# A change to a kernel

A Trainium2 kernel in Tile for eight cores. Each change is traced through the code before it is run; then its result is given, and at the end why.

## The inputs

From the reference program:

~~~python
kernel_name = 'mk_prb_d1_jaxref_r8_9a3f7e'
_drawn_inputs = setup_float32
def setup_float32(seed: int=0):
    np.random.seed(seed)
    _w = jnp.asarray
    def _L0_attn_setup():
        import jax, jax.numpy as jnp
        import numpy as np
        B, S, E, H = (4, 256, 128, 16)
        D = E // H
        def _split_heads(x):
            b, s, _ = x.shape
            return x.reshape(b, s, H, D).transpose(0, 2, 1, 3)
        key = jax.random.key(0)
        ks = jax.random.split(key, 6)
        scale = 1.0 / np.sqrt(E)
        return {'inputs': jax.random.normal(ks[0], (B, S, E), dtype=jnp.float32), 'Wq': jax.random.normal(ks[1], (E, E), dtype=jnp.float32) * scale, 'bq': jnp.zeros((E,), dtype=jnp.float32), 'Wk': jax.random.normal(ks[2], (E, E), dtype=jnp.float32) * scale, 'bk': jnp.zeros((E,), dtype=jnp.float32), 'Wv': jax.random.normal(ks[3], (E, E), dtype=jnp.float32) * scale, 'bv': jnp.zeros((E,), dtype=jnp.float32), 'Wo': jax.random.normal(ks[4], (E, E), dtype=jnp.float32) * scale, 'bo': jnp.zeros((E,), dtype=jnp.float32)}
    _L0_attn_in = _L0_attn_setup()
    def _L0_ffn_setup():
        import jax, jax.numpy as jnp
        import numpy as np
        TOP_K = 2
        key = jax.random.key(0)
        k0, k1, k2, k3, k4 = jax.random.split(key, 5)
        B, S, D, H, E = (4, 256, 128, 256, 8)
        x = jax.random.normal(k0, (B, S, D), dtype=jnp.float32)
        router_w = jax.random.normal(k1, (E, D), dtype=jnp.float32) * D ** (-0.5)
        w_gate = jax.random.normal(k2, (E, D, H), dtype=jnp.float32) * D ** (-0.5)
        w_up = jax.random.normal(k3, (E, D, H), dtype=jnp.float32) * D ** (-0.5)
        w_down = jax.random.normal(k4, (E, H, D), dtype=jnp.float32) * H ** (-0.5)
        return {'x': x, 'router_w': router_w, 'w_gate': w_gate, 'w_up': w_up, 'w_down': w_down}
    _L0_ffn_in = _L0_ffn_setup()
    _d = {'L0_attn_inputs': _L0_attn_in['inputs'], 'L0_attn_Wq': _L0_attn_in['Wq'], 'L0_attn_bq': _L0_attn_in['bq'], 'L0_attn_Wk': _L0_attn_in['Wk'], 'L0_attn_bk': _L0_attn_in['bk'], 'L0_attn_Wv': _L0_attn_in['Wv'], 'L0_attn_bv': _L0_attn_in['bv'], 'L0_attn_Wo': _L0_attn_in['Wo'], 'L0_attn_bo': _L0_attn_in['bo'], 'L0_ffn_router_w': _L0_ffn_in['router_w'], 'L0_ffn_w_gate': _L0_ffn_in['w_gate'], 'L0_ffn_w_up': _L0_ffn_in['w_up'], 'L0_ffn_w_down': _L0_ffn_in['w_down']}
    _x0 = _d['L0_attn_inputs']
    _d['L0_attn_inputs'] = jax.random.normal(jax.random.fold_in(jax.random.key(0), 1), (4, 1024, 128), dtype=_x0.dtype)
    del _x0
    return _d
def setup_float32(seed=0):
    import zlib
    import numpy as np
    out = dict(_drawn_inputs(seed))
    spreads = {'L0_attn_bq': (0.0, 0.8),
     'L0_attn_bk': (0.0, 0.8),
     'L0_attn_bv': (0.0, 0.1),
     'L0_attn_bo': (0.0, 0.1)}
    factors = {}
    for name, (base, spread) in spreads.items():
        noise = np.random.default_rng([zlib.crc32(name.encode()), seed]).standard_normal(out[name].shape)
        drawn = base * np.exp(spread * noise) if base else spread * noise
        out[name] = jnp.asarray(drawn.astype(out[name].dtype))
    for name, factor in factors.items():
        out[name] = (out[name] * factor).astype(out[name].dtype)
    return out
def setup_inputs():
    return {k: jnp.asarray(v).astype(jnp.bfloat16) for k, v in setup_float32(0).items()}
~~~

## The kernel

This version passes the check below.

~~~python
from itertools import zip_longest
import concourse.bass as bass
from concourse import mybir
from concourse.libnrt import (
    PhysicalAddress,
    get_dma_mask_from_physical,
    logical_to_physical_core_id,
)
F32 = mybir.dt.float32
BF16 = mybir.dt.bfloat16
I32 = mybir.dt.int32
ALU = mybir.AluOpType
ACT = mybir.ActivationFunctionType
AX = mybir.AxisListType
SAFE_SCORE = 70.0
def input_shard_spec():
    return {"L0_attn_inputs": (("core_a", "core_b"), "hbm", None)}
def _constants(nc, cp):
    ident = cp.tile([128, 128], BF16, name="ident")
    nc.gpsimd.memset(ident[:], 1.0)
    nc.gpsimd.affine_select(
        out=ident[:], in_=ident[:], compare_op=ALU.is_equal, fill=0.0,
        base=0, pattern=[[-1, 128]], channel_multiplier=1,
    )
    scr = cp.tile([128, 2], F32, name="scr")
    nc.gpsimd.memset(scr[:], 1e-5)
    vext = cp.tile([128, 8, 16, 9], BF16, name="vext")
    nc.gpsimd.memset(vext[:, :, :, 8:9], 1.0)
    recv = cp.tile([128, 8, 512], BF16, name="recv")
    nc.gpsimd.memset(recv[:, 1:8].bitcast(F32), 0.0)
    xnTo = cp.tile([128, 512], BF16, name="xnTo")
    return ident, scr, vext, recv, xnTo
def kernel(tc, ins, outs):
    nc = tc.nc
    out = outs[0]
    x_in = ins["L0_attn_inputs"]
    Wq, Wk, Wv, Wo = (ins["L0_attn_" + n] for n in ("Wq", "Wk", "Wv", "Wo"))
    bq, bk, bv, bo = (ins["L0_attn_" + n] for n in ("bq", "bk", "bv", "bo"))
    rw, wg, wu, wd = (ins["L0_ffn_" + n] for n in ("router_w", "w_gate", "w_up", "w_down"))
    PE, DVE, POOL, SP, ACTE = (
        mybir.EngineType.PE,
        mybir.EngineType.DVE,
        mybir.EngineType.Pool,
        mybir.EngineType.SP,
        mybir.EngineType.Activation,
    )
    INV = 1.0 / (8.0**0.5)
    with (
        tc.sbuf_pool(name="const", bufs=1) as cp,
        tc.sbuf_pool(name="pp", bufs=4) as ppool,
        tc.sbuf_pool(name="hp", bufs=3) as hpool,
        tc.psum_pool(name="ps", bufs=1) as ps,
        tc.psum_pool(name="pw", bufs=1) as pw,
        tc.psum_pool(name="po", bufs=1) as po,
        tc.manual_schedule(),
        tc.collective(
            replica_groups=[list(range(8))],
            shared_outs=[(consts := _constants(nc, cp))[3][:], consts[4][:]], sems=4,
        ) as cc,
    ):
        ident, scr, vext, recv, xnTo = consts
        xs = cp.tile([128, 4, 128], BF16, name="xs")
        x_rows = x_in[0].rearrange("(p j) d -> p j d", j=4)
        nc.sync.dma_start(out=xs[:, 0:2], in_=x_rows[:, 0:2])
        nc.sync.dma_start(out=xs[:, 2:4], in_=x_rows[:, 2:4])
        wqk = cp.tile([128, 2, 128], BF16, name="wqk")
        wg_sb = cp.tile([128, 8, 256], BF16, name="wg_sb")
        nc.sync.dma_start(out=wg_sb[:, 0:4], in_=wg[0:4].rearrange("e d h -> d e h"))
        nc.sync.dma_start(out=wqk[:, 1], in_=Wk[:, :])
        nc.sync.dma_start(out=wqk[:, 0], in_=Wq[:, :])
        bqk = cp.tile([128, 2], BF16, name="bqk")
        nc.sync.dma_start(out=bqk[:, 0:1], in_=bq[:].unsqueeze(1))
        nc.sync.dma_start(out=bqk[:, 1:2], in_=bk[:].unsqueeze(1))
        rw_sb = cp.tile([8, 128], BF16, name="rw_sb")
        nc.sync.dma_start(out=rw_sb[:], in_=rw[:, :])
        nc.sync.dma_start(out=wg_sb[:, 4:8], in_=wg[4:8].rearrange("e d h -> d e h"))
        wvo = cp.tile([128, 2, 128], BF16, name="wvo")
        nc.sync.dma_start(out=wvo[:, 0], in_=Wv[:, :])
        bvo_bc = cp.tile([128, 2, 128], BF16, name="bvo_bc")
        nc.sync.dma_start(out=bvo_bc[:, 0], in_=bv[:].unsqueeze(0).to_broadcast([128, 128]))
        wu_sb = cp.tile([128, 8, 256], BF16, name="wu_sb")
        nc.sync.dma_start(out=bvo_bc[:, 1], in_=bo[:].unsqueeze(0).to_broadcast([128, 128]))
        wd_sb = cp.tile([128, 8, 2, 128], BF16, name="wd_sb")
        ones = cp.tile([128, 512], BF16, name="ones")
        nc.vector.memset(ones[:], 1.0)
        bcol = cp.tile([128, 2], F32, name="bcol")
        nc.scalar.activation(scr[:, 0:1], scr[:, 1:2], ACT.Sqrt)
        idv = ident[:].rearrange("p (g s d) -> p s g d", g=4, s=4)
        km = cp.tile([128, 4], F32, name="km")
        nc.vector.tensor_reduce(out=km[:], in_=idv, axis=AX.XY, op=ALU.add)
        kone = cp.tile([128, 5], F32, name="kone")
        nc.vector.tensor_reduce(out=kone[:, 0:4], in_=idv[:, :, :, 0], axis=AX.X, op=ALU.add)
        nc.vector.tensor_copy(out=kone[:, 4:5], in_=kone[:, 0:1])
        qm = cp.tile([128, 4], F32, name="qm")
        nc.vector.tensor_scalar(
            out=qm[:], in0=kone[:, 1:5], scalar1=-1.0, scalar2=1.0, op0=ALU.mult, op1=ALU.add
        )
        blk = cp.tile([128, 16], F32, name="blk")
        nc.vector.tensor_reduce(
            out=blk[:], in_=ident[:].rearrange("p (h d) -> p h d", d=8), axis=AX.X, op=ALU.add
        )
        warm = ps.tile([128, 2, 512], F32, name="warm", offset=8192)
        for i in range(54):
            nc.tensor.matmul(warm[:, i % 2, 0:64], lhsT=ones[:, 0:128], rhs=ones[:, 0:64], start=True, stop=True)
        stats = cp.tile([128, 4, 6], F32, name="stats")
        mv = cp.tile([128, 4, 2], F32, name="mv")
        rstd = cp.tile([128, 4], F32, name="rstd")
        std = cp.tile([128, 4], F32, name="std")
        xn = cp.tile([128, 4, 128], BF16, name="xn")
        xnTm = cp.tile([128, 512], BF16, name="xnTm")
        xnT = (xnTm, xnTo)
        def ln_stats(a, b):
            for j in range(a, b):
                nc.vector.bn_stats(out=stats[:, j], in_=xs[:, j])
            for j in range(a, b):
                nc.vector.bn_aggr(out=mv[:, j], in_=stats[:, j])
            nc.scalar.activation(std[:, a:b], mv[:, a:b, 1], ACT.Sqrt, bias=scr[:, 1:2])
        def ln_apply(j):
            nc.vector.tensor_scalar(
                out=xn[:, j], in0=xs[:, j], scalar1=mv[:, j, 0:1], scalar2=rstd[:, j : j + 1],
                op0=ALU.subtract, op1=ALU.mult,
            )
        qc = cp.tile([128, 512], BF16, name="qc")
        kc = cp.tile([128, 2, 512], BF16, name="kc")
        qT = cp.tile([128, 4, 512], BF16, name="qT")
        kT = cp.tile([128, 4, 2, 512], BF16, name="kT")
        tg = cp.tile([128, 16, 512], F32, name="tg")
        def xtrans(js, pool, tag):
            tp = pool.tile([128, len(js), 128], BF16, name="tp", tag=tag)
            for i, j in enumerate(js):
                nc.tensor.transpose(tp[:, i], xn[:, j], ident[:])
            return tp
        def proj(i, h, pool, tag):
            w = pool.tile([128, 512], F32, name="w", tag=tag)
            nc.tensor.matmul(w[:], lhsT=wqk[:, i], rhs=xnT[h][:], start=True, stop=True)
            return w
        def wgate(c):
            return wg_sb[:, c // 2, (c % 2) * 128 : (c % 2 + 1) * 128]
        def gate_tanh(c0, nc_, t0, nt, r):
            gp = ps.tile([128, nc_, nt], F32, name="gp", offset=4096 * r)
            for c in range(c0, c0 + nc_):
                nc.tensor.matmul(
                    gp[:, c - c0], lhsT=wgate(c), rhs=xnTm[:, t0 : t0 + nt], start=True, stop=True,
                )
            nc.scalar.activation(tg[:, c0 : c0 + nc_, t0 : t0 + nt], gp[:], ACT.Tanh, scale=0.5)
        def kset(s, h):
            nc.gpsimd.tensor_scalar(
                out=kT[:, s, h], in0=kc[:, h], scalar1=km[:, s : s + 1], scalar2=kone[:, s + 1 : s + 2],
                op0=ALU.mult, op1=ALU.add,
            )
        def qset(s):
            nc.gpsimd.tensor_scalar(
                out=qT[:, s], in0=qc[:], scalar1=qm[:, s : s + 1], scalar2=0.0, op0=ALU.mult, op1=ALU.add
            )
        def bias(dst, w, i, a):
            nc.vector.tensor_scalar(
                out=dst, in0=w[:], scalar1=bcol[:, i : i + 1], scalar2=0.0, op0=ALU.add, op1=ALU.max,
                accum_out=am[:, 0, a : a + 1],
            )
        def lowest(src, a):
            nc.vector.tensor_scalar(
                out=junk[:], in0=src, scalar1=-1.0, scalar2=0.0, op0=ALU.mult, op1=ALU.max,
                accum_out=am[:, 1, a : a + 1],
            )
        def arms():
            for arm in tc.SwitchCoreId([POOL], n=128):
                base = arm.logical - arm.logical % 8
                yield arm, arm.logical % 8, [
                    logical_to_physical_core_id(base + k, arm.node_id_4) % 128 for k in range(8)
                ]
        def swap():
            for arm, r, phys in arms():
                to = PhysicalAddress.from_phys(phys[r ^ 1], node_id=arm.node_id_4)
                cc.remote_dma(
                    xnTo[:], xnTm[:], remote_sem=cc.sems[3], pid=to.pnc, routing_id=to.rid,
                    dma_engine_mask=get_dma_mask_from_physical(phys[r], phys[r ^ 1]),
                )
                cc.wait_entry_barrier(synchronizes=[recv[:], xnTo[:]])
                cc.wait_inc(
                    cc.sems[3], get_dma_mask_from_physical(phys[r ^ 1], phys[r]).bit_count(), acquire=[xnTo[:]]
                )
        def flat(t):
            return t[:].rearrange("p j t -> p (j t)")
        xmT = cp.tile([128, 4, 128], BF16, name="xmT")
        rwT = cp.tile([128, 8], BF16, name="rwT")
        lgc = cp.tile([128, 5, 8], F32, name="lgc")
        lg = cp.tile([128, 4, 8], F32, name="lg")
        mw = cp.tile([128, 4, 8], F32, name="mw")
        mx8 = cp.tile([128, 4, 8], F32, name="mx8")
        rep = cp.tile([128, 4, 8], F32, name="rep")
        sel = cp.tile([128, 4, 8], F32, name="sel")
        th = cp.tile([128, 4, 8], F32, name="th")
        gs = cp.tile([128, 4], F32, name="gs")
        gate = cp.tile([128, 4, 8], BF16, name="gate")
        am = cp.tile([128, 3, 3], F32, name="am")
        junk = cp.tile([128, 512], BF16, name="junk")
        pr = cp.tile([128, 1], F32, name="pr")
        bmax = cp.tile([1, 1], F32, name="bmax")
        okf = cp.tile([1, 1], I32, name="okf")
        def match(j):
            nc.vector.match_replace(out=rep[:, j], in_to_replace=mx8[:, j], in_values=lg[:, j], imm_value=-3.0e38)
        ln_stats(0, 2)
        ln_stats(2, 4)
        nc.gpsimd.tensor_copy(out=bcol[:], in_=bqk[:])
        nc.scalar.activation(scr[:, 0:1], scr[:, 1:2], ACT.Exp)
        nc.vector.reciprocal(rstd[:, 0:2], std[:, 0:2])
        ln_apply(0)
        ln_apply(1)
        nc.vector.reciprocal(rstd[:, 2:4], std[:, 2:4])
        tr = ps.tile([128, 4, 128], BF16, name="tr", offset=0)
        for j in range(4):
            nc.tensor.transpose(tr[:, j], xs[:, j], ident[:])
        ta = xtrans((0, 1), pw, "w")
        ln_apply(2)
        nc.vector.tensor_copy(out=xnTm[:, 0:256], in_=flat(ta))
        ln_apply(3)
        gate_tanh(0, 4, 0, 256, 1)
        tb = xtrans((2, 3), po, "o")
        gate_tanh(4, 4, 0, 256, 2)
        nc.vector.tensor_copy(out=xnTm[:, 256:512], in_=flat(tb))
        nc.vector.tensor_copy(out=xmT[:], in_=tr[:])
        swap()
        ko = proj(1, 0, po, "o")
        cq = proj(0, 0, pw, "w")
        gate_tanh(0, 4, 256, 256, 0)
        bias(kc[:, 0], ko, 1, 1)
        bias(qc[:], cq, 0, 0)
        tw = pw.tile([128, 8], BF16, name="tw", tag="w")
        nc.tensor.transpose(tw[:], rw_sb[:], ident[0:8, 0:8])
        gate_tanh(4, 4, 256, 256, 1)
        nc.scalar.dma_start(out=wu_sb[:], in_=wu[:].rearrange("e d h -> d e h"))
        gate_tanh(8, 2, 0, 512, 2)
        ko = proj(1, 1, po, "o")
        nc.vector.tensor_copy(out=rwT[:], in_=tw[:])
        gate_tanh(10, 2, 0, 512, 0)
        nc.scalar.dma_start(out=wd_sb[:], in_=wd[:].rearrange("e (c p) d -> p e c d", p=128))
        w = pw.tile([128, 5, 8], F32, name="w", tag="w")
        for j in range(4):
            nc.tensor.matmul(w[:, j], lhsT=xmT[:, j], rhs=rwT[:], start=True, stop=True)
        nc.tensor.matmul(w[:, 4], lhsT=ones[:, 0:128], rhs=rwT[:], start=True, stop=True)
        bias(kc[:, 1], ko, 1, 2)
        lowest(kc[:, 0], 1)
        lowest(qc[:], 0)
        lowest(kc[:, 1], 2)
        nc.vector.tensor_tensor(out=am[:, 2], in0=am[:, 0], in1=am[:, 1], op=ALU.max)
        nc.vector.scalar_tensor_tensor(
            out=pr[:], in0=am[:, 2, 1:2], scalar=am[:, 2, 2:3], in1=am[:, 2, 0:1], op0=ALU.max, op1=ALU.mult
        )
        nc.scalar.dma_start(out=wvo[:, 1], in_=Wo[:, :])
        gate_tanh(12, 2, 0, 512, 1)
        gate_tanh(14, 2, 0, 512, 2)
        kset(0, 0)
        qset(0)
        kset(0, 1)
        kset(1, 0)
        qset(1)
        kset(1, 1)
        for s in range(2, 4):
            kset(s, 0)
            qset(s)
            kset(s, 1)
        def churn(at, n):
            nc.tensor.matmul(
                at[:, 0:n], lhsT=ones[:, 0:128], rhs=ones[:, 0:n], start=True, stop=True, skip_group_check=True
            )
        def vproj(h):
            w = (po if h else pw).tile([128, 512], F32, name="w", tag="o" if h else "w")
            for _ in range(3 * h):
                churn(w, 512)
            for j in range(4):
                nc.tensor.matmul(
                    w[:, j * 128 : (j + 1) * 128], lhsT=xnT[h][:, j * 128 : (j + 1) * 128], rhs=wvo[:, 0],
                    start=True, stop=True,
                )
            return w
        bd_ps = po.tile([1, 16], F32, name="bd_ps", tag="o")
        nc.tensor.matmul(bd_ps[:], lhsT=pr[:], rhs=blk[:], start=True, stop=True)
        nc.vector.reduce_max(out=bmax[:], in_=bd_ps[:], axis=AX.X)
        nc.vector.tensor_scalar(out=okf[:], in0=bmax[:], scalar1=SAFE_SCORE / INV, scalar2=None, op0=ALU.is_le)
        nc.vector.tensor_copy(out=lgc[:], in_=w[:])
        nc.vector.tensor_tensor(
            out=mw[:], in0=mv[:, :, 0].unsqueeze(2).to_broadcast([128, 4, 8]),
            in1=lgc[:, 4].unsqueeze(1).to_broadcast([128, 4, 8]), op=ALU.mult,
        )
        nc.vector.tensor_tensor(out=lg[:], in0=lgc[:, 0:4], in1=mw[:], op=ALU.subtract)
        nc.vector.tensor_tensor(
            out=lg[:], in0=lg[:], in1=rstd[:].unsqueeze(2).to_broadcast([128, 4, 8]), op=ALU.mult
        )
        nc.scalar.activation(th[:], lg[:], ACT.Tanh, scale=0.5)
        def vbias(h, w):
            nc.vector.tensor_tensor(
                out=vext[:, 4 * h : 4 * h + 4, :, 0:8],
                in0=w[:].rearrange("p (b h d) -> p b h d", h=16, d=8),
                in1=bvo_bc[:, 0].rearrange("p (h d) -> p h d", d=8).unsqueeze(1).to_broadcast([128, 4, 16, 8]),
                op=ALU.add,
            )
        gT = cp.tile([8, 512], BF16, name="gT")
        gD = nc.dram_tensor("gD", [8, 512], BF16)
        gB = cp.tile([128, 8, 512], BF16, name="gB")
        xge = cp.tile([128, 8, 512], BF16, name="xge")
        xbo = cp.tile([128, 4, 128], F32, name="xbo")
        def gate_bc():
            w = pw.tile([128, 512], F32, name="w", tag="w")
            w = w[0:8]
            for j in range(4):
                nc.tensor.matmul(
                    w[:, j * 128 : (j + 1) * 128], lhsT=gate[:, j], rhs=ident[:], start=True, stop=True
                )
            nc.vector.tensor_copy(out=gT[:], in_=w)
            nc.sync.dma_start(out=gD[:], in_=gT[:])
            for e in range(0, 8, 4):
                nc.sync.dma_start(
                    out=gB[:, e : e + 4], in_=gD[e : e + 4].unsqueeze(0).to_broadcast([128, 4, 512])
                )
            for e in range(8):
                scale_x(e)
            nc.gpsimd.tensor_tensor(
                out=xbo[:], in0=xs[:], in1=bvo_bc[:, 1].unsqueeze(1).to_broadcast([128, 4, 128]), op=ALU.add
            )
        def scale_x(e):
            nc.gpsimd.tensor_tensor(out=xge[:, e], in0=gB[:, e], in1=xnTm[:], op=ALU.mult)
        hT = cp.tile([128, 16, 512], BF16, name="hT")
        def gm(c):
            w = pw.tile([128, 512], F32, name="w", tag="w")
            nc.tensor.matmul(w[:], lhsT=wgate(c), rhs=xnTm[:], start=True, stop=True)
            nc.vector.scalar_tensor_tensor(
                out=hT[:, c], in0=tg[:, c], scalar=1.0, in1=w[:], op0=ALU.add, op1=ALU.mult
            )
        def up(c):
            w = pw.tile([128, 512], F32, name="w", tag="w")
            nc.tensor.matmul(
                w[:], lhsT=wu_sb[:, c // 2, (c % 2) * 128 : (c % 2 + 1) * 128], rhs=xge[:, c // 2],
                start=True, stop=True,
            )
            nc.vector.tensor_tensor(out=hT[:, c], in0=hT[:, c], in1=w[:], op=ALU.mult)
        res = cp.tile([128, 2, 128], F32, name="res")
        accs = []
        def down_mm(out, j, c, start, stop):
            nc.tensor.matmul(
                out, lhsT=hT[:, c, j * 128 : (j + 1) * 128], rhs=wd_sb[:, c // 2, c % 2],
                start=start, stop=stop, skip_group_check=True,
            )
        def down(j, c, start=False):
            if start:
                accs.append(pw.tile([128, 4, 128], F32, name="acc", tag="w"))
            down_mm(accs[0][:, j], j, c, start, False)
        def beside(p):
            return o_ps[p][:, 288:416].unsqueeze(1) if p == 0 else o_ps[p][:, 256:512].rearrange(
                "p (j d) -> p j d", j=2
            )
        def down_o(p, c):
            for i, j in enumerate(((0,), (2, 3))[p]):
                down_mm(beside(p)[:, i], j, c, False, False)
        def down_o_end(p):
            x = xbo[:, (0, 2)[p] : (1, 4)[p]]
            nc.vector.tensor_tensor(out=x, in0=beside(p), in1=x, op=ALU.add)
        pieces = [(slice(0, 2), slice(0, 128)), (slice(2, 4), slice(0, 64)), (slice(2, 4), slice(64, 128))]
        sizes = [256, 128, 128]
        banks = [
            [(p, s, kb, g) for kb in range(k0, k0 + 512 // sizes[p])]
            for p in range(3) for s in range(4) for k0 in range(0, 8, 512 // sizes[p]) for g in range(4)
        ]
        steps = [banks[i : i + 3] for i in range(0, len(banks), 3)]
        NS = len(steps)
        o_ps = {}
        outb = cp.tile([128, 4, 128], BF16, name="outb")
        at = cp.tile([128, 4, 16, 8], BF16, name="at")
        atT = cp.tile([128, 4, 128], BF16, name="atT")
        def scores(k, st=None, extra=0):
            st = st or ps.tile([128, len(steps[k]), 512], F32, name="st", offset=6144 * (k % 2))
            if extra > 0:
                churn(st[:, 0], min(extra, 512))
            for items in zip_longest(*([(u, i, it) for i, it in enumerate(bank)] for u, bank in enumerate(steps[k]))):
                for u, i, (p, s, kb, g) in filter(None, items):
                    tiles, rows = pieces[p]
                    nc.tensor.matmul(
                        st[:, u, i * sizes[p] : (i + 1) * sizes[p]].rearrange("p (j r) -> p j r", j=2),
                        lhsT=kT[32 * g : 32 * g + 32, s, kb // 4, (kb % 4) * 128 : (kb % 4 + 1) * 128],
                        rhs=qT[32 * g : 32 * g + 32, s].rearrange("p (j r) -> p j r", j=4)[:, tiles, rows],
                        start=True, stop=True,
                    )
            return st
        busy = ps.tile([128, 512], F32, name="busy", offset=0)
        for _ in range(3):
            churn(busy, 512)
        ahead_st = [scores(0), ps.tile([128, 3, 512], F32, name="st", offset=6144)]
        ok = nc.values_load(okf[0:1, 0:1], engines=[PE, DVE], min_val=0, max_val=1)
        with tc.If(ok == 0, preferred_fallthrough_block=False):
            for j in range(4):
                nm = hpool.tile([128, 4, 4, 32], BF16, name="nm")
                nc.vector.memset(nm[:], 0.0)
                for h in range(16):
                    g, s = divmod(h, 4)
                    r = 8 * ((s + 1) % 4)
                    sc = ahead_st[h % 2][:, 0:2]
                    for kk in range(2):
                        nc.tensor.matmul(
                            sc[:, kk],
                            lhsT=qT[32 * g : 32 * g + 32, s, j * 128 : (j + 1) * 128],
                            rhs=kT[32 * g : 32 * g + 32, s, kk],
                            start=True, stop=True,
                        )
                    nc.vector.tensor_reduce(
                        out=nm[:, s, g, r : r + 1], in_=sc, axis=AX.XY, op=ALU.max, negate=True,
                    )
                nt = ahead_st[1][:, 2, 0:256].bitcast(BF16).rearrange("p (s t) -> p s t", s=4)
                for s in range(4):
                    nc.tensor.transpose(nt[:, s], nm[:, s].rearrange("p g c -> p (g c)"), ident[:])
                nc.vector.tensor_tensor(
                    out=qT[:, :, j * 128 : (j + 1) * 128], in0=qT[:, :, j * 128 : (j + 1) * 128],
                    in1=nt, op=ALU.add,
                )
            scores(0, ahead_st[0])
        scores(1, ahead_st[1])
        def last_of_two(s, kb, g):
            return s % 2 and kb == 7 and g == 3
        def pvmul(p, s, kb, g, pt):
            nj, j0 = sizes[p] // 128, (0, 2, 3)[p]
            fresh = p not in o_ps
            if fresh:
                o_ps[p] = po.tile([128, 512], F32, name="o_ps", tag="o")
            o4 = o_ps[p][:, 0 : 144 * nj].rearrange("p (j h d) -> p j h d", j=nj, h=16)
            h = 4 * g + s
            for j in range(nj):
                nc.tensor.matmul(
                    o4[:, j, h], lhsT=pt[:, j * 128 : (j + 1) * 128], rhs=vext[:, kb, h],
                    start=fresh, stop=(s == 3 and kb == 7 and g == 3 and j == nj - 1),
                    skip_group_check=True,
                )
                fresh = False
            if last_of_two(s, kb, g):
                o = o_ps[p][:, 0 : 144 * nj].rearrange("p (x f t d) -> p x f t d", f=2, t=2, d=9)[:, :, s // 2]
                a = at[:, j0 : j0 + nj].rearrange("p j h d -> p (j h d)").rearrange(
                    "p (x f t d) -> p x f t d", f=2, t=2, d=8
                )[:, :, s // 2]
                rl = hpool.tile([128, 4 * nj, 2, 1], F32, name="rl")
                nc.vector.reciprocal(rl[:], o[:, :, :, 8:9])
                nc.vector.tensor_tensor(
                    out=a, in0=o[:, :, :, 0:8], in1=rl[:].to_broadcast([128, 4 * nj, 2, 8]), op=ALU.mult
                )
                if p < 2 and s == 3:
                    down_o_end(p)
        def attr(p):
            j0, nj = (0, 2, 3)[p], sizes[p] // 128
            atp = pw.tile([128, nj, 128], BF16, name="atp", tag="w")
            for j in range(nj):
                nc.tensor.transpose(atp[:, j], at[:, j0 + j].rearrange("p h d -> p (h d)"), ident[:])
            nc.vector.tensor_copy(out=atT[:, j0 : j0 + nj], in_=atp[:])
        def finish(p):
            tiles, rows = pieces[p]
            q0, n = (0, 256, 384)[p], sizes[p] // 2
            aT = atT[:].rearrange("p j t -> p (j t)")
            acc = accs[0][rows, tiles]
            for j in range(2):
                nc.tensor.matmul(
                    acc[:, j], lhsT=aT[:, q0 + j * n : q0 + (j + 1) * n], rhs=wvo[:, 1],
                    start=False, stop=False, skip_group_check=True,
                )
            nc.vector.tensor_tensor(out=outb[rows, tiles], in0=acc, in1=xbo[rows, tiles], op=ALU.add)
        rhl = cp.tile([128, 2, 2, 128], BF16, name="rhl")
        def split():
            tiles, rows = pieces[2]
            nc.vector.tensor_tensor(out=res[rows], in0=accs[0][rows, tiles], in1=xbo[rows, tiles], op=ALU.add)
            nc.vector.tensor_copy(out=rhl[rows, 0], in_=res[rows])
            nc.vector.tensor_tensor(out=rhl[rows, 1], in0=res[rows], in1=rhl[rows, 0], op=ALU.subtract)
        def finish_base():
            rows = pieces[2][1]
            last = [ps.tile([128, 128], F32, name="last", offset=4096 + 2048 * j) for j in range(2)]
            for j in range(2):
                for i in range(2):
                    nc.tensor.matmul(
                        last[j][rows], lhsT=ident[rows, rows], rhs=rhl[rows, i, j], start=i == 0, stop=False
                    )
            return last
        def finish_last(last):
            rows = pieces[2][1]
            aT = atT[:].rearrange("p j t -> p (j t)")
            for j in range(2):
                nc.tensor.matmul(
                    last[j][rows], lhsT=aT[:, 384 + j * 64 : 448 + j * 64], rhs=wvo[:, 1],
                    start=False, stop=True,
                )
            nc.vector.tensor_copy(out=outb[rows, 2], in_=last[0][rows])
            nc.scalar.copy(out=outb[rows, 3], in_=last[1][rows])
        ov = out[:].rearrange("b (h p j) d -> p (b h) (j d)", h=2, p=128, j=4)
        def gather(p):
            tiles, rows = pieces[p]
            cols = slice(tiles.start * 128, tiles.stop * 128)
            mine = outb[:].rearrange("p j d -> p (j d)")[rows, cols]
            nc.sync.dma_start(out=ov[rows, 0, cols], in_=mine)
            for arm, r, phys in arms():
                masks = [get_dma_mask_from_physical(phys[k], phys[0]) for k in range(8)]
                if r == 0:
                    cc.wait_inc(
                        cc.sems[p], sum(m.bit_count() for m in masks[1:]), acquire=[recv[rows, :, cols]]
                    )
                else:
                    to = PhysicalAddress.from_phys(phys[0], node_id=arm.node_id_4)
                    cc.remote_dma(
                        recv[rows, r, cols], mine,
                        remote_sem=cc.sems[p], pid=to.pnc, routing_id=to.rid, dma_engine_mask=masks[r],
                    )
            cuts = (64, 112, 128) if p == 2 else (rows.start, rows.stop)
            for lo, hi in zip(cuts, cuts[1:]):
                nc.sync.dma_start(out=ov[lo:hi, 1:8, cols], in_=recv[lo:hi, 1:8, cols])
        def top_two():
            for j in range(4):
                nc.vector.max(out=mx8[:, j], in_=lg[:, j])
            nc.vector.memset(mx8[:, :, 2:8], 3.0e38)
            for j in range(4):
                match(j)
        def gates():
            nc.vector.tensor_scalar(out=th[:], in0=th[:], scalar1=1.0, scalar2=0.5, op0=ALU.add, op1=ALU.mult)
            nc.vector.tensor_tensor(out=sel[:], in0=rep[:], in1=lg[:], op=ALU.not_equal)
            nc.vector.tensor_tensor(out=th[:], in0=th[:], in1=sel[:], op=ALU.mult)
            nc.vector.reduce_sum(out=gs[:], in_=th[:], axis=AX.X)
            nc.vector.tensor_scalar(out=gs[:], in0=gs[:], scalar1=1e-10, scalar2=2.0, op0=ALU.add, op1=ALU.mult)
            nc.vector.reciprocal(gs[:], gs[:])
            nc.vector.tensor_tensor(
                out=gate[:], in0=th[:], in1=gs[:].unsqueeze(2).to_broadcast([128, 4, 8]), op=ALU.mult
            )
        def idle(*ns):
            w = pw.tile([128, 512], F32, name="w", tag="w")
            for n in ns:
                churn(w, n)
        late, early, done = {1: [(gate_bc,)]}, {}, {}
        units = [(gm, c) for c in range(7)] + [(up, c) for c in range(7)] + [(gm, 7), (up, 7)]
        units += [(gm, c) for c in range(8, 16)] + [(up, c) for c in range(8, 16)]
        for k, (f, c) in enumerate(units, 2):
            late[k] = [(f, c)]
            if f is up:
                done[c] = k
        FIRST = k + 1
        late[24].append((attr, 0))
        late[33].append((attr, 1))
        side = []
        for p, ks in enumerate((range(2, 23), range(25, 33))):
            left = list(range(16))
            for k in ks:
                for c in [c for c in left if done[c] + 1 < k][: 1 + p * (k % 2)]:
                    early.setdefault(k, []).append((down_o, p, c))
                    left.remove(c)
            side += [(j, c) for c in left for j in ((0,), (2, 3))[p]]
        side += [(1, c) for c in range(16)]
        side = [(down, j, c, False) for j, c in sorted(side, key=lambda u: (u[0] > 1, u[1]))]
        side[0] = side[0][:3] + (True,)
        cut = [i for i, u in enumerate(side) if u[1] > 1][0]
        side[cut:cut] = [(finish, 0), (gather, 0), "next"]
        side += [(finish, 1), (gather, 1), (split,)]
        spare = {
            k: 832 - sum({gm: 512, up: 512, gate_bc: 512, down_o: 128 + 128 * (a[:1] == [1])}.get(f, 0) for f, *a in late[k] + early.get(k, []))
            for k in range(1, FIRST)
        }
        print(NS, FIRST, len(side), done, {k: len(v) for k, v in early.items()})
        def run(items, budget):
            while items and budget > 0:
                it = items.pop(0)
                if it == "next":
                    return
                it[0](*it[1:])
                budget -= it[0] is down
        top_two()
        gates()
        for h, w in enumerate([vproj(0), vproj(1)]):
            vbias(h, w)
        todo = []
        for k in range(NS):
            st = ahead_st[k]
            n = len(steps[k])
            pt = ppool.tile([128, n, 512], BF16, name="pt", tag="p")
            nc.scalar.activation(pt[:], st[:, 0:n], ACT.Exp, scale=INV)
            if 1 <= k < NS - 1:
                ahead_st.append(scores(k + 1, None, spare.get(k, 0)))
            for f, *a in early.get(k, []):
                f(*a)
            while todo:
                it = todo.pop(0)
                pvmul(*it)
                if last_of_two(*it[1:4]):
                    break
            for u, bank in enumerate(steps[k]):
                for i, it in enumerate(bank):
                    n = sizes[it[0]]
                    todo.append((*it, pt[:, u, i * n : (i + 1) * n]))
            for f, *a in late.get(k, []):
                f(*a)
            if k == NS - 1:
                base = finish_base()
            if k >= FIRST:
                if k < NS - 2 and (not side or type(side[0]) is not tuple or side[0][0] is not down):
                    idle(512)
                run(side, 7)
        assert not side
        for it in todo:
            pvmul(*it)
        attr(2)
        finish_last(base)
        gather(2)
~~~

## The check

Each version is built for the chip and then run in the instruction-level simulator with its race detector on. The run must end, and the outputs must be finite and agree with the reference within bounds. A version can fail by a data race, a semaphore race, a deadlock, NaN or inf, wrong values, a read of memory that it has not written, or a refusal by the build. The simulator fills memory that was never written with NaN and refuses most reads of bytes that still belong to an earlier tile. Tile gives a tile its slot at its first write; tiles of one tag take their slots in the order in which the code first writes them, while other ready work may be reordered; a deadlock over slots is found when the kernel is built.

## Change 1, to the kernel above

~~~diff
--- before.py
+++ after.py
@@ -207,7 +207,7 @@
         ln_apply(0)
         ln_apply(1)
         nc.vector.reciprocal(rstd[:, 2:4], std[:, 2:4])
-        tr = ps.tile([128, 4, 128], BF16, name="tr", offset=0)
+        tr = ps.tile([128, 5, 128], BF16, name="tr", offset=0)
         for j in range(4):
             nc.tensor.transpose(tr[:, j], xs[:, j], ident[:])
         ta = xtrans((0, 1), pw, "w")
@@ -217,21 +217,20 @@
         gate_tanh(0, 4, 0, 256, 1)
         tb = xtrans((2, 3), po, "o")
         gate_tanh(4, 4, 0, 256, 2)
+        nc.tensor.transpose(tr[:, 4, 0:8], rw_sb[:], ident[0:8, 0:8])
         nc.vector.tensor_copy(out=xnTm[:, 256:512], in_=flat(tb))
-        nc.vector.tensor_copy(out=xmT[:], in_=tr[:])
+        nc.vector.tensor_copy(out=xmT[:], in_=tr[:, 0:4])
+        nc.vector.tensor_copy(out=rwT[:], in_=tr[:, 4, 0:8])
         swap()
         ko = proj(1, 0, po, "o")
         cq = proj(0, 0, pw, "w")
         gate_tanh(0, 4, 256, 256, 0)
         bias(kc[:, 0], ko, 1, 1)
         bias(qc[:], cq, 0, 0)
-        tw = pw.tile([128, 8], BF16, name="tw", tag="w")
-        nc.tensor.transpose(tw[:], rw_sb[:], ident[0:8, 0:8])
         gate_tanh(4, 4, 256, 256, 1)
         nc.scalar.dma_start(out=wu_sb[:], in_=wu[:].rearrange("e d h -> d e h"))
         gate_tanh(8, 2, 0, 512, 2)
         ko = proj(1, 1, po, "o")
-        nc.vector.tensor_copy(out=rwT[:], in_=tw[:])
         gate_tanh(10, 2, 0, 512, 0)
         nc.scalar.dma_start(out=wd_sb[:], in_=wd[:].rearrange("e (c p) d -> p e c d", p=128))
         w = pw.tile([128, 5, 8], F32, name="w", tag="w")
@@ -525,14 +524,13 @@
                 churn(w, n)
         late, early, done = {1: [(gate_bc,)]}, {}, {}
         units = [(gm, c) for c in range(7)] + [(up, c) for c in range(7)] + [(gm, 7), (up, 7)]
-        units += [(gm, c) for c in range(8, 16)] + [(up, c) for c in range(8, 16)]
+        units += [(gm, c) for c in range(8, 16)] + [(up, c) for c in range(8, 12)] + [(attr, 0)]
+        units += [(up, c) for c in range(12, 16)] + [(attr, 1)]
         for k, (f, c) in enumerate(units, 2):
             late[k] = [(f, c)]
             if f is up:
                 done[c] = k
         FIRST = k + 1
-        late[24].append((attr, 0))
-        late[33].append((attr, 1))
         side = []
         for p, ks in enumerate((range(2, 23), range(25, 33))):
             left = list(range(16))
@@ -589,7 +587,7 @@
             if k >= FIRST:
                 if k < NS - 2 and (not side or type(side[0]) is not tuple or side[0][0] is not down):
                     idle(512)
-                run(side, 7)
+                run(side, 8)
         assert not side
         for it in todo:
             pvmul(*it)
~~~

### Trace

1. The diff, in order.
- `tr` grows from [128, 4, 128] to [128, 5, 128] BF16 at `ps` offset 0.
- The router-weight transpose goes to `tr[:, 4, 0:8]`. `xmT` now copies `tr[:, 0:4]`, and `rwT` copies `tr[:, 4, 0:8]` before `swap()`.
- The `tw` tile (`pw` tag "w"), its transpose and its copy are removed.
- `units` gains `(attr, 0)` after `up` 11 and `(attr, 1)` after `up` 15. The two `late[...]` appends (24 and 33) are removed. `late`, `done`, `FIRST`, `spare` and the use of tag "w" change.
- `run(side, 7)` becomes `run(side, 8)`.

2. The widened `tr`. It holds 5 x 128 x 2 = 1280 bytes per partition at offset 0, inside one 2 KiB bank. The transpose reads `rw_sb` (8 partitions, 128 columns) with `ident[0:8, 0:8]`, giving [128, 8] BF16. The count of 8 is even and the start is byte 1024, word aligned. The Trainium skill's PSUM page says such transposes write pairs of 2-byte slots as a word, and here every pair is an aligned word. Does its bit clearing harm the four data blocks? That page says only bits are cleared, not data, and nothing accumulates in `tr`. Closed.

3. Who writes `rw_sb` and reads `rwT`? `nc.sync.dma_start(out=rw_sb[:], in_=rw[:, :])` is issued far above. `rwT` is next read by the router matmuls (`rhs=rwT[:]`), after its copy. The copy on VectorE reads PSUM and writes SBUF, a legal pair. The next tenant of offset 0 is `gate_tanh(0, 4, 256, 256, 0)`, written after both copies in code order, so its first write waits for `tr`'s release. Between them stand gate tiles with r = 1 and 2, at 4096 and 8192, clear of `tr`. Removing `tw` takes one tenant from tag "w": `cq` is then followed by the [128, 5, 8] `w`, whose wait is on the `bias(qc[:], cq, 0, 0)` read. No cycle arises.

4. The unit numbering. Enumeration from 2 gives: gm 0..6 at k = 2..8; up 0..6 at 9..15; gm 7 at 16, up 7 at 17; gm 8..15 at 18..25; up 8..11 at 26..29; `attr(0)` at 30; up 12..15 at 31..34; `attr(1)` at 35. `FIRST` is 36, formerly 34. `done` is 9..15 for c = 0..6, 17 for c = 7, 26..29 for 8..11, 31..34 for 12..15. The loop's `for k, (f, c)` unpacks `(attr, 0)` properly, and `spare` covers every k below 36.

5. Is `at` ready for each `attr`? Banks: piece 0 has 4 x 4 x 4 = 64, pieces 1 and 2 have 32 each, 128 in all; 43 steps, the last of 2 banks, so NS = 43. Piece 0 ends in step 21, piece 1 (banks 64..95) in step 31. The `pvmul` calls trail by a step or slightly more because of the break at `last_of_two`; both `attr` calls are now later than before. Each result is first read in `finish`, later still. Closed.

6. `early`. For p = 0 (k = 2..22, one per step): c 0..6 go at k = 11..17, and c 7 at k = 19 since 17 + 1 < 19. Left: 8..15. For p = 1 (k = 25..32, two on odd k): c 0,1 at 25; 2 at 26; 3,4 at 27; 5 at 28; 6,7 at 29; 8 at 30; 9,10 at 31 (28 + 1 < 31); 11 at 32. Left: 12..15. So the same `down_o` set as before.

7. `side`. Piece 0 leaves 8 entries with j = 0; piece 1 leaves 4 x 2 = 8 with j = 2, 3; j = 1 adds 16. Sorted with `u[0] > 1` last: 24 downs for j ≤ 1, then 8. `cut` = 24, where `(finish, 0), (gather, 0), "next"` is inserted; `(finish, 1), (gather, 1), (split,)` closes the list.

8. Can `run` empty it? Trips are k = 36..42, budget 8. k = 36: downs 1..8; k = 37: 9..16; k = 38: 17..24, budget 0, stop. k = 39: `finish(0)`, `gather(0)`, "next" returns. k = 40: 8 downs. k = 41: `finish(1)`, `gather(1)`, `split`. k = 42 is idle, with `finish_base()` after `split`. The assertion holds.

9. Tag "w" during these trips. `acc` is created by the first `down` at k = 36: `accs.append(pw.tile([128, 4, 128], F32, name="acc", tag="w"))`. `pw` has `bufs=1`, so the tag has one slot. `acc` is accessed until `split` at k = 41. Does any other "w" tile get its first write between? `attr(1)` is at k = 35, before; `attr(2)` comes after the loop. The remaining candidate is `idle`: `w = pw.tile([128, 512], F32, name="w", tag="w")`.

10. The guard of `idle`: `k < NS - 2 and (not side or type(side[0]) is not tuple or side[0][0] is not down)`, with NS - 2 = 41. At k = 36, 37, 38 the head is a `down`: skipped. At k = 39 the 24 downs are gone exactly, and the head is `(finish, 0)`: a tuple whose first item is not `down`. 39 < 41, so `idle(512)` runs before `run`. With the old numbers, budget 7 from k = 34 left heads 21 of 24 at k = 37 (a down), 0 of 8 at k = 38 and 7 of 8 at k = 39 (downs); `finish` was always reached inside a trip that began with a down, and at k = 40 `side` was empty, with `acc` already finished by `split`. So the passing code never met this.

11. Consequence. The churn matmul of `idle` is the first write of a new "w" tile, and needs the slot `acc` holds. `acc` is released only after its last accessors: the `finish(0)` matmuls, 8 downs, `finish(1)` and `split`, all written after the churn. Under `tc.manual_schedule()` the PE stream keeps the churn ahead of those `acc` matmuls; even if other ready work moves, the new tile waits on the release. The churn waits for `acc`, and the `acc` matmuls stand behind the churn on the same engine. That is a cycle, on every schedule that keeps code order.

12. Weighing. The `tr` hunk and the `attr` moves close at steps 2 to 5. The budget of 8 divides 24 evenly, which exposes the `finish` head at the start of trip 39 and admits `idle` while `acc` is live. The forecast is a slot deadlock on `pw` tag "w", expected when the kernel is built, before any value is computed.

Verdict before the run: it deadlocks (chance of passing: 4 in 100).

### Result

The version deadlocked.

~~~text
concourse.bass_interp.DeadlockException: Deadlock detected!
Tile w_2083 (needed by I-2084, InstMatmult from kernel.py::262) is waiting for a slot of tag 'w' (without tag= or offset=, a tile's tag is its name) of pool 'pw' (bufs=1); all of that tag's slots are held by acc_1974.
If the tiles on a line above must be live at the same time, raise bufs= for their tag or give some of them another tag.
Core 0, ins I-2085, InstMatmult from kernel.py::454 deadlocked waiting for instruction I-2084, InstMatmult from kernel.py::262 to start in instruction I-2085
Core 0, ins I-2086, InstMatmult from kernel.py::454 deadlocked waiting for instruction I-2085, InstMatmult from kernel.py::454 to start in instruction I-2086
Core 0, ins I-2087, InstTensorTensor from kernel.py::458 deadlocked waiting for instruction I-2086, InstMatmult from kernel.py::454 to complete in instruction I-2087
Core 0, ins I-2087, InstTensorTensor from kernel.py::458 deadlocked waiting for instruction I-2085, InstMatmult from kernel.py::454 to complete in instruction I-2087
Core 0, ins I-2088, InstDMACopy from kernel.py::489 deadlocked waiting for instruction I-2087, InstTensorTensor from kernel.py::458 to complete in instruction I-2088
Core 0, ins I-2089, BassTileSwitchBlock from kernel.py::166 deadlocked waiting for instruction I-2087, InstTensorTensor from kernel.py::458 to complete in instruction I-2089
Core 0, ins I-2218, InstDMACopy from kernel.py::504 deadlocked waiting for instruction I-2110, InstRemoteWaitInc from kernel.py::493 to complete in instruction I-2218
Core 0, ins I-2218, InstDMACopy from kernel.py::504 deadlocked waiting for instruction I-2200, InstRemoteWaitInc from kernel.py::493 to complete in instruction I-2218
Core 0, ins I-2218, InstDMACopy from kernel.py::504 deadlocke
~~~

## Trying a fix

Steps 10 and 11 found it: `w_2083` and churn I-2084 are the `idle` tile of trip 39, `acc_1974` holds the slot, and I-2085 and I-2086 are the `finish(0)` matmuls. `idle` must wait until `side` is empty; mending its guard keeps the budget of 8.

~~~diff
--- before.py
+++ after.py
@@ -586,5 +586,5 @@
                 base = finish_base()
             if k >= FIRST:
-                if k < NS - 2 and (not side or type(side[0]) is not tuple or side[0][0] is not down):
+                if k < NS - 2 and not side:
                     idle(512)
                 run(side, 8)
~~~

`side` empties only at trip 41, where `k < NS - 2` is already false, so no `idle` tile comes between the first `down` and `split`. The next tile of tag "w" is then that of `attr(2)`, after the last access to `acc`. `split` at trip 41 still precedes `finish_base` at trip 42. The widened `tr` and the moved `attr` calls have not yet been checked by a complete run, so a hidden fault there is the remaining risk. Chance of passing: 91 in 100.

The patched version passed the check.

The run confirms the repair as a whole (not on a chip); it tests neither the `tr` hunk nor the `attr` moves alone. The patch cures the fault and keeps the budget of 8, but gives up the filler matmul of `idle`, whose guard is now false on each trip. That "`idle` must wait until `side` is empty" holds for its tile of tag "w" from the first `down` on. Filler need not use that tag: `scores` can put it into its own `st` tile, through `extra`, while `acc` is live.

## Why change 1 failed

The rule, from the notes to the check and the error text: a tile takes its slot at its first write and waits for a free slot of its tag, so with one slot, on an engine that keeps code order (as here under `tc.manual_schedule()`), no new tile can be written ahead of the holder's remaining accesses on the same engine. Before the change, the budget of 7 kept a `down` at the head of `side` on each trip until `split` was written; only then, at k = 40, did `idle` run.

On a chip. The build stops while the instructions are being ordered, so no program exists and nothing reaches a chip.

The trace in hindsight. Step 10 decided it and holds: the head at k = 39 is `(finish, 0)` and the guard lets `idle` run. Step 11 drew the cycle, and the result settles its remark on other ready work: the filler matmul stayed ahead. The passing run of the patched version bears out steps 8 and 12: with `idle` held back, the 8-down trips empty `side`, and neither the `tr` hunk nor the `attr` moves fail the check.

To carry over. When a per-trip budget or the start of a work list changes, list the head of the list at each trip and check every guard that tests it, above all one that opens a tile of a one-slot tag while a long-lived accumulator holds that slot.
